# A change to a kernel

A Trainium2 kernel in raw Bass. Each change is traced through the code before it is run; then its result is given, and at the end why.

## The inputs

The reference program's inputs, by name, type and shape:

~~~text
L0_attn_x: float32 [16, 256, 128]
L0_attn_in_proj_w: float32 [772, 128]
L0_attn_conv_w: float32 [512, 4]
L0_attn_conv_b: float32 [512]
L0_attn_dt_bias: float32 [4]
L0_attn_A_log: float32 [4]
L0_attn_D: float32 [4]
L0_attn_norm_w: float32 [256]
L0_attn_out_proj_w: float32 [128, 256]
L0_attn_ln_w: float32 [128]
L0_attn_ln_b: float32 [128]
L0_ffn_w_q: float32 [128, 512]
L0_ffn_w_k: float32 [128, 512]
L0_ffn_w_gate: float32 [128, 64]
L0_ffn_value_experts: float32 [8, 8, 128, 64]
L0_ffn_output_experts: float32 [8, 8, 64, 128]
L1_attn_Wq: float32 [128, 128]
L1_attn_bq: float32 [128]
L1_attn_Wk: float32 [128, 128]
L1_attn_bk: float32 [128]
L1_attn_Wv: float32 [128, 128]
L1_attn_bv: float32 [128]
L1_attn_gamma: float32 [128]
L1_attn_beta: float32 [128]
L1_ffn_phi: float32 [128, 64, 32]
L1_ffn_W: float32 [64, 128, 128]
L1_ffn_b: float32 [64, 128]
~~~

## The kernel

This version passes the check below. Parts that the changes do not touch are left out, as marked.

~~~python
from contextlib import ExitStack
import concourse.bass as bass
from concourse import mybir
F32 = mybir.dt.float32
F32R = mybir.dt.float32r
BF16 = mybir.dt.bfloat16
I32 = mybir.dt.int32
ALU = mybir.AluOpType
ACT = mybir.ActivationFunctionType
AX = mybir.AxisListType
NB, L, D = 16, 256, 128
P = 128
C = L // P
NH, HD = 4, 64
DI = NH * HD
NCH = (DI + 2 * D) // P
TAPS = 4
EPS = 1e-5
HB, DH, NE = 8, 64, 8
# ... lines 20 to 26 left out
SHIFT = 0.21
NX, NS = 64, 32
S = NX * NS
SB = S // P
XB = P // NS
TT = NB * C
BK, BB = 4, NB // 4
RSQRT_SEED = float(0x5F3759DF)
RSQRT_STEPS = 3
RSQRT_OPS = 3 + 4 * RSQRT_STEPS
# ... lines 37 to 39 left out
def wait(eng, sem, value):
    if not isinstance(value, int) or value > 0:
        eng.wait_ge(sem, value)
def newton(pool, wait_apart, done, k, source, var, scale, eps, v, h, y, t):
    wait_apart(pool, source)
    pool.tensor_scalar(v[:], var, scale, eps, ALU.mult, ALU.add).then_inc(done, 1)
    wait_apart(pool, (done, k + 1))
    pool.tensor_scalar(h[:], v[:], -0.5, None, ALU.mult).then_inc(done, 1)
    pool.tensor_scalar(y[:].bitcast(I32), v[:].bitcast(I32), -0.5, RSQRT_SEED,
                       ALU.mult, ALU.add).then_inc(done, 1)
    for s in range(RSQRT_STEPS):
# ... lines 51 to 55 left out
        pool.tensor_scalar(t[:], t[:], 1.5, None, ALU.add).then_inc(done, 1)
# ... lines 57 to 74 left out
def token_blocks(nc, kept, x, xT, in_wT, conv_w, conv_b, dt_bias, A_log, Dh, norm_w, out_wT, ln_w, ln_b,
# ... lines 76 to 78 left out
    with ExitStack() as ctx:
        def sb(name, shape, dt=F32):
            return ctx.enter_context(nc.sbuf_tensor(name, [P] + shape, dt))
        def sem(name):
            return kept.enter_context(nc.semaphore(name))
        id_f = sb("id_f", [P])
# ... lines 85 to 91 stand in the diff
        hof = sb("hof", [P])
        hof_n = sb("hof_n", [P])
        h16 = sb("h16", [HL])
        rot_s = sb("rot_s", [P])
        cos_s = sb("cos_s", [L])
# ... lines 97 to 103 stand in the diff
        cw = sb("cw", [NCH, TAPS])
        cb = sb("cb", [NCH])
# ... lines 106 to 111 left out
        wq_f = sb("wq_f", [HB * DH])
        wk_f = sb("wk_f", [HB * DH])
# ... lines 114 to 122 left out
        veL = sb("veL", [NE, HB * DH], F32R)
        oe = sb("oe", [HP, NE, D])
        x_all = oe[:, :, :, :].rearrange("p a e d -> p (a e d)")
        idfold = sb("idfold", [HB * NE])
        numbers = sb("numbers", [HB, NE])
        number = sb("number", [HB])
        pick = sb("pick", [HP, 2, DH], BF16)
        wl = sb("wl", [3 * D])
        bq_s = sb("bq_s", [1])
        bk_s = sb("bk_s", [1])
# ... lines 133 to 144 stand in the diff
        xt_in = sb("xt_in", [2, L])
        x_in = sb("x_in", [2, C, D])
# ... lines 147 to 151 left out
        btok = sb("btok", [P])
        gm = sb("gm", [C, P])
# ... lines 154 to 167 stand in the diff
        ra = sb("ra", [C, D])
        na = sb("na", [C, D])
# ... lines 170 to 173 left out
        eg = sb("eg", [C, HB, NE])
        g = sb("g", [C, HB, NE])
        gx = sb("gx", [C, HB])
        geq = sb("geq", [C, HB, NE])
# ... lines 178 to 181 left out
        vals = sb("vals", [C, HB, DH])
        r3 = sb("r3", [2, 2, 3])
        pr = ve_f[:, 2048:3584].rearrange("p (q s a n) -> p q s a n", q=2, s=2, a=3)
        pt = sb("pt", [2, 2, 3, P])
# ... lines 186 to 192 left out
        x2 = sb("x2", [2, C, D])
        x2T = sb("x2T", [2, L])
        gl = wk_f[:, :].rearrange("p (a n) -> p a n", a=2)
        ks = sb("ks", [1])
        km = sb("km", [1])
        kmh = sb("kmh", [HL])
        ql = sb("ql", [2, L])
# ... lines 200 to 208 left out
        rc2 = sb("rc2", [C, D])
        ncn = sb("ncn", [C, D])
# ... lines 211 to 214 left out
        bank = [ctx.enter_context(nc.psum_tensor(f"bk{i}", [P, C, 512], F32)) for i in (0, 2)]
        ps_v = bank
# ... lines 217 to 221 left out
        Y, Z = NB - 2, NB - 1
        def rows_of(b):
            return ps_a[:, L:2 * L] if b == Y else ps_o[:, L:2 * L]
# ... lines 225 to 228 left out
        ready = sem("ready")
        x_all_in = sem("x_all_in")
        experts_in = sem("experts_in")
        prep = sem("prep")
        prep_act = sem("prep_act")
        dt_ps = sem("dt_ps")
        x_in_sem = [sem(f"x_in_sem{u}") for u in range(2)]
# ... lines 236 to 248 stand in the diff
                  (hof, head_of), (rot_s, rot), (cos_s, cosT), (sin_s, sinT), (w8_s, w8),
                  (out_w0, out_wT), (cw0, conv_w), (cb0, conv_b), (nw, norm_w),
# ... lines 251 to 263 left out
        def rstd_of(n):
            return nbuf[n][4]
        def stats(dve, n, src, b):
            stt, mv = nbuf[n][0], nbuf[n][1]
            for c in range(C):
                dve.bn_stats(stt[:, c, :], src[:, c, :]).then_inc(norms[n]["moments"], 1)
            for c in range(C):
                wait_both(dve, (norms[n]["moments"], 2 * C * b + c + 1))
                dve.bn_aggr(mv[:, c, :], stt[:, c, :]).then_inc(norms[n]["moments"], 1)
        def rsqrt(pool, n, b, scale, eps, source, per):
# ... lines 274 to 284 stand in the diff
            sp.dma_start(in_w[:], in_wT).then_inc(x_all_in, 16)
            sp.dma_start(x_all, xT).then_inc(x_all_in, 16)
            for dst, src in CONSTS:
                sp.dma_start(dst[:], src).then_inc(ready, 16)
            for dst, src, n in ROWS:
                sp.dma_start(dst[:], row(src, n)).then_inc(ready, 16)
            for dst, src in COLS:
                sp.dma_start(dst[:], src.rearrange("(p a) -> p a", a=1)).then_inc(ready, 16)
# ... lines 293 to 329 left out
        def _(pe):
# ... lines 331 to 428 left out
            def b_qk(b, u, hp):
# ... lines 430 to 438 left out
                mm3(bankq[:, L:2 * L], wkH[:, pe_cols], wkL[:, pe_cols], x1H[:, u, :], x1L[:, u, :]
                    ).then_inc(q["b_qk_ps"], 1)
            def b_values(b, u, e):
                if e < 2:
                    pe.wait_ge(q["b_qk"], HP * b + 2 * e + 2)
                elif e == 2:
                    pe.wait_ge(q["b_v0"], b + 1)
                else:
                    wait(pe, q["b_v"], (NE - 1) * b + e - 2)
# ... lines 448 to 450 left out
                last.then_inc(q["b_v_ps"], 1)
            def b_oht(b):
                pe.wait_ge(q["b_gate"], 7 * b + 7)
                wait(pe, q["b_x2t"], b - 1)
                pe.transpose(ps_o[:, P:2 * P], oh[:].rearrange("p c h e -> p (c h e)"), id_f[:]
                             ).then_inc(q["b_oht_ps"], 1)
            def b_scores(b, hp):
                if hp == 0:
                    wait(pe, q["b_v"], (NE - 1) * b + NE - 2)
                    pe.wait_ge(q["b_qk"], HP * (b + 1))
                else:
                    wait(pe, q["b_pt"], HB * b + 2 * hp)
# ... lines 463 to 474 left out
                last.then_inc(q["b_s_ps"], 1)
            def b_turn(b, h):
                pe.wait_ge(q["b_p"], 2 * HB * b + 2 * h + 2)
                for k in range(3):
                    last = pe.transpose(ps_v[0][:, h % 2, k * P:(k + 1) * P],
                                        pr[:, h // 2 % 2, h % 2, k, :], id_f[:])
                last.then_inc(q["b_pt_ps"], 1)
# ... lines 482 to 488 stand in the diff
                for a in range(2):
                    half = slice(64 * a, 64 * a + 64)
                    pe.matmul(ps_o[half, 0:L], vals[:, 0, 2 * hp + a, :], pt[:, hp % 2, a, 0:2, :],
                              start=True, stop=False, skip_group_check=True)
                for a in range(2):
                    half = slice(64 * a, 64 * a + 64)
                    last = pe.matmul(ps_o[half, P:L], vals[:, 1, 2 * hp + a, :], pt[:, hp % 2, a, 2, :],
                                     start=False, stop=True, skip_group_check=True)
                last.then_inc(q["b_pv"], 1)
            def b_rgb(b, hp):
                pe.wait_ge(q["b_rgs"], HP * b + hp + 1)
                if hp == 0:
                    pe.wait_ge(q["b_oht"], b + 1)
# ... lines 502 to 507 left out
            def b_choice(b, u, c):
                if c == 0:
                    pe.wait_ge(q["b_oht"], b + 1)
                if (b, c) != (Z, 1):
                    wait(pe, q["b_mo"], OUTS * b + NE * c)
                else:
                    wait(pe, q["b_pt"], HB * NB)
                rows = slice(64 * c, 64 * c + 64)
# ... lines 516 to 519 left out
            def b_start(b, u):
                wait(pe, q["b_v"], (NE - 1) * capped(b + 2))
# ... lines 522 to 801 left out
        def _(act):
            def copy(dst, src):
                return nc.scalar.activation(dst, src, ACT.Copy)
            def a_cin(b, half):
# ... lines 806 to 810 left out
                for j in range(2):
                    ch = 2 * half + j
                    nc.scalar.activation(cacc[:, ch, :], ps_a[:, j * L:(j + 1) * L], ACT.Identity,
                                         scale=cw[:, ch, TAPS - 1:TAPS], bias=cb[:, ch:ch + 1])
                copy(cin[:, 2 * half:2 * half + 2, TAPS - 1:], ps_a[:].rearrange("p (j n) -> p j n", j=2)
# ... lines 816 to 822 stand in the diff
                act.wait_ge(q["a_conv"], NCH * (TAPS - 1) * (b + 1))
                wait(act, q["a_y_ps"], b)
                nc.scalar.activation(xbc[:], cacc[:], ACT.Tanh).then_inc(q["a_th"], 1)
            def a_lx(b, c):
# ... lines 827 to 829 left out
                nc.scalar.activation(lx[:, c, :, :].rearrange("p h t -> p (h t)"), ps_a[:], ACT.Exp
                                     ).then_inc(q["a_lx"], 1)
            def a_btok(b):
                act.wait_ge(q["a_bg_ps"], b + 1)
                wait(act, q["a_st_ps"], b)
                copy(btok[:], ps_a[:, 0:P]).then_inc(q["a_btok"], 1)
                wait(act, q["a_int"], 2 * b)
                nc.scalar.activation(ep[:], ps_a[:, 3 * P:3 * P + NH], ACT.Exp).then_inc(q["a_ep"], 1)
            def a_st(b):
                act.wait_ge(q["a_st_ps"], b + 1)
                wait(act, q["a_int_ps"], b)
                copy(st[:], ps_a[:, 0:DI]).then_inc(q["a_st"], 1)
            def a_sq(b):
                act.wait_ge(q["a_yg"], b + 1)
                for c in range(C):
                    if c == 1:
                        act.wait_ge(q["a_sq"], C * b + 1)
                    nc.scalar.activation(sq[:], yg[:, c, :], ACT.Square, scale=0.5, accum_out=ssq[:, c:c + 1]
                                         ).then_inc(q["a_sq"], 1)
            def a_yt(b):
                act.wait_ge(q["a_yt_ps"], b + 1)
                wait(act, q["a_op_ps"], b)
                copy(yT[:].rearrange("p j n -> p (j n)"), ps_a[:]).then_inc(q["a_yt"], 1)
            def a_x1h(b, u):
                act.wait_ge(q["a_x1t_ps"], b + 1)
                wait(act, q["b_v_ps"], NE * (b - 1))
                wait(act, q["b_start"], b - 1)
                copy(x1H[:, u, :], ps_a[:, 0:L]).then_inc(q["a_x1h"], 1)
            def b_eg(b):
                act.wait_ge(q["b_g_ps"], b + 1)
                wait(act, q["b_gate"], 7 * b)
                nc.scalar.activation(eg[:].rearrange("p c h e -> p (c h e)"), ps_o[:, 0:P], ACT.Exp, scale=-1.0
                                     ).then_inc(q["b_eg"], 1)
            def b_qk(b, hp):
                act.wait_ge(q["b_qk_ps"], HP * b + hp + 1)
                wait(act, q["b_s_ps"], HP * b)
                copy(qk[:, hp, :, :].rearrange("p a n -> p (a n)"), ps_v[hp // 2][:, hp % 2, :]
                     ).then_inc(q["b_qk"], 1)
            def b_v0(b):
                act.wait_ge(q["b_v_ps"], NE * b + 1)
                wait(act, q["b_pv"], HP * b)
                copy(vals[:].rearrange("p c h k -> p c (h k)"), ps_v[0][:]).then_inc(q["b_v0"], 1)
            def b_oht(b, u):
                act.wait_ge(q["b_oht_ps"], b + 1)
                wait(act, q["b_m_ps"], C * (b - 1))
                copy(ohT[:, u, :], ps_o[:, P:2 * P]).then_inc(q["b_oht"], 1)
            def b_probs(b, h):
                hp, s, a = h // 2, h // 2 % 2, h % 2
                act.wait_ge(q["b_max"], 2 * HP * b + 2 * hp + 2)
                if h >= 4:
                    wait(act, q["b_pt_ps"], HB * b + h - 3)
                else:
                    wait(act, q["b_rg"], 2 * HP * b)
                sc = ps_v[0][:, a, :]
                nc.scalar.activation(pr[:, s, a, 0, :], sc[:, 0:P], ACT.Exp, bias=r3[:, s, a, 0:1],
                                     accum_out=rs[:, 0, h:h + 1]).then_inc(q["b_p"], 1)
                nc.scalar.activation(pr[:, s, a, 1:3, :].rearrange("p a b -> p (a b)"), sc[:, P:3 * P], ACT.Exp,
                                     bias=r3[:, s, a, 1:2], accum_out=rs[:, 1, h:h + 1]).then_inc(q["b_p"], 1)
            def b_pt(b, h):
                hp, s, a = h // 2, h // 2 % 2, h % 2
# ... lines 890 to 897 stand in the diff
                copy(rgS[:], rg[:, :, 2 * hp:2 * hp + 2].unsqueeze(3).to_broadcast([P, C, 2, DH])
                     ).then_inc(q["b_rgs"], 1)
            def b_rgb(b, hp):
# ... lines 901 to 903 left out
                copy(rgb[:].rearrange("p c n -> p (c n)"), ps_o[:, L:2 * L]).then_inc(q["b_rgb"], 1)
            def b_oa(b):
# ... lines 906 to 911 stand in the diff
            def c_gelu(b):
                act.wait_ge(q["c_qk_ps"], b + 1)
                wait(act, q["c_q"], b)
                wait(act, q["c_km"], 2 * b)
# ... lines 916 to 921 stand in the diff
            def c_x3t(b):
                act.wait_ge(q["c_x3t_ps"], b + 1)
                wait(act, x3_stored, 32 * b)
                copy(x3T[:], linear_of(b)[:, 0:L]).then_inc(q["c_x3t"], 1)
            act.wait_ge(ready, READY)
            nc.scalar.activation(wqH[:], wq_f[:], ACT.Copy, scale=SCALE).then_inc(prep_act, 1)
            copy(wkH[:], wk_f[:]).then_inc(prep_act, 1)
            copy(wgH[:], wg_f[:]).then_inc(prep_act, 1)
            nc.scalar.activation(ea[:], alog[:], ACT.Exp).then_inc(prep_act, 1)
            copy(id_r[:], id_f[:]).then_inc(prep_act, 1)
            act.wait_ge(prep, SOFT + 2)
            nc.scalar.activation(su[:], sa[:], ACT.Exp, scale=-1.0).then_inc(prep_act, 1)
            def slot(r, u, a, b, o, c, more):
# ... lines 935 to 942 left out
                if b:
                    b_qk(t - 1, 1)
                    b_qk(t - 1, 2)
                    b_qk(t - 1, 3)
                if a:
                    a_btok(t)
                if b:
                    b_v0(t - 1)
# ... lines 951 to 961 stand in the diff
                if b:
                    b_probs(t - 1, 0)
# ... lines 964 to 967 left out
                if b:
                    b_probs(t - 1, 1)
                    b_oht(t - 1, 1 - u)
                    b_pt(t - 1, 0)
                    b_pt(t - 1, 1)
                    b_rgs(t - 1, 0)
# ... lines 974 to 979 stand in the diff
                    b_pt(t - 1, 2)
# ... lines 981 to 986 stand in the diff
                    b_rgb(t - 1, 1)
                    b_probs(t - 1, 6)
# ... lines 989 to 992 left out
                if b:
                    b_rgb(t - 1, 2)
                    b_pt(t - 1, 6)
# ... lines 996 to 1010 left out
            copy(veH[:].rearrange("p e n -> p (e n)"), ve_f[:]).then_inc(prep_act, 1)
# ... lines 1012 to 1017 left out
                    slot(pair, u, True, True, True, True, True)
# ... lines 1019 to 1032 stand in the diff
            V = nc.vector
            def a_conv(b, half, taps=range(1, TAPS)):
                dve.wait_ge(q["a_cin"], 2 * b + half + 1)
                n0 = (TAPS - 1) * (NCH * b + 2 * half)
                for k in taps:
                    for j in range(2):
# ... lines 1039 to 1041 left out
                            wait(dve, q["a_conv"], n0 + 2 * (k - 2) + j + 1)
                        V.scalar_tensor_tensor(cacc[:, ch, :], cin[:, ch, tap:tap + L], cw[:, ch, tap:tap + 1],
# ... lines 1044 to 1050 stand in the diff
                dve.wait_ge(q["a_th"], b + 1)
                V.scalar_tensor_tensor(xbc[:], xbc[:], 1.0, cacc[:], ALU.add, ALU.mult).then_inc(q["a_xbc"], 1)
            def a_xd(b):
                dve.wait_ge(q["a_xt_ps"], b + 1)
                ps = ps_a[:].rearrange("p (c h d) -> p c h d", c=C, h=NH)
                V.tensor_tensor(xd[:], ps, dt_all[:, b * C:(b + 1) * C, :].unsqueeze(3).to_broadcast([P, C, NH, HD]), ALU.mult
                                ).then_inc(q["a_xd"], 1)
                V.tensor_tensor(xD[:], ps, d_h[:].unsqueeze(1).unsqueeze(3).to_broadcast([P, C, NH, HD]), ALU.mult
# ... lines 1059 to 1065 left out
            def a_gm(b):
                dve.wait_ge(q["a_ep"], b + 1)
                wait(dve, q["a_mx"], C * b)
                V.tensor_tensor(gm[:], ps_a[:, P:3 * P].rearrange("p (c t) -> p c t", c=C),
                                causal_s[:].unsqueeze(1).to_broadcast([P, C, P]), ALU.mult).then_inc(q["a_gm"], 1)
            def a_int(b):
                dve.wait_ge(q["a_int_ps"], b + 1)
                dve.wait_ge(q["a_ep"], b + 1)
                V.tensor_tensor(inter[:], ps_a[:, DI:2 * DI].rearrange("p (h d) -> p h d", h=NH),
                                ep[:].unsqueeze(2).to_broadcast([P, NH, HD]), ALU.mult).then_inc(q["a_int"], 1)
                dve.wait_ge(q["a_int"], 2 * b + 1)
# ... lines 1077 to 1088 stand in the diff
                dve.wait_ge(norms["rms"]["rstd"], RSQRT_OPS * (b + 1))
                dve.wait_ge(q["a_op_ps"], b + 1)
                for c in range(C):
                    V.scalar_tensor_tensor(ra[:, c, :], ps_a[:, c * D:(c + 1) * D], V_r[:, c:c + 1], x_in[:, u, c, :],
                                           ALU.mult, ALU.add).then_inc(q["a_r"], 1)
# ... lines 1094 to 1100 stand in the diff
                dve.wait_ge(q["a_n"], 2 * b + 1)
                dve.wait_ge(q["a_xb"], b + 1)
                V.tensor_tensor(na[:], na[:], xb[:], ALU.add).then_inc(q["a_n"], 1)
                dve.wait_ge(q["a_n"], 2 * b + 2)
                stats(dve, "ln2", na, b)
            def a_ln2(b):
                wait(dve, q["a_x1t_ps"], b)
                dve.wait_ge(norms["ln2"]["rstd"], RSQRT_OPS * (b + 1))
                for c in range(C):
                    ins = V.tensor_scalar(x1[:, c, :], na[:, c, :], nbuf["ln2"][1][:, c, 0:1],
                                          rstd_of("ln2")[:, c:c + 1], ALU.subtract, ALU.mult)
                ins.then_inc(q["a_x1"], 1)
            def a_x1l(b, u):
                dve.wait_ge(q["a_x1h"], b + 1)
                V.tensor_tensor(x1L[:, u, :], ps_a[:, 0:L], x1H[:, u, :].bitcast(F32), ALU.subtract
                                ).then_inc(q["a_x1l"], 1)
            def b_gate(b):
                k = 7 * b
                n = q["b_gate"]
                dve.wait_ge(q["b_eg"], b + 1)
                V.tensor_scalar(eg[:], eg[:], 1.0, None, ALU.add).then_inc(n, 1)
# ... lines 1122 to 1127 stand in the diff
                                ).then_inc(n, 1)
                wait(dve, n, k + 4)
                V.tensor_tensor(geq[:], geq[:], w8_s[:].unsqueeze(1).unsqueeze(1).to_broadcast([P, C, HB, NE]),
# ... lines 1131 to 1134 left out
                V.tensor_tensor(oh[:], geq[:], g2[:].unsqueeze(3).to_broadcast([P, C, HB, NE]), ALU.is_equal
                                ).then_inc(n, 1)
            def b_v(b, e):
                if e == 1:
                    wait_both(dve, (q["b_v_ps"], NE * b + 2), (q["b_v0"], b + 1), (q["b_gate"], 7 * b + 7))
                else:
                    wait_both(dve, (q["b_v_ps"], NE * b + e + 1), (q["b_v"], (NE - 1) * b + e - 1))
                V.copy_predicated(vals[:], oh[:, :, :, e:e + 1].bitcast(I32).to_broadcast([P, C, HB, DH]),
                                  ps_v[e % 2][:].rearrange("p c (h k) -> p c h k", h=HB)).then_inc(q["b_v"], 1)
            def b_max(b, hp):
                n, k, s = q["b_max"], 2 * HP * b + 2 * hp, hp % 2
                dve.wait_ge(q["b_s_ps"], HP * b + hp + 1)
                if hp >= 2:
                    wait(dve, q["b_p"], 2 * HB * b + 4 * (hp - 2) + 4)
# ... lines 1149 to 1152 left out
            def b_rg(b, hp):
                n, k = q["b_rg"], 2 * HP * b + 2 * hp
                heads = slice(2 * hp, 2 * hp + 2)
                dve.wait_ge(q["b_p"], 2 * HB * b + 4 * hp + 4)
# ... lines 1157 to 1159 left out
                V.tensor_tensor(rg[:, :, heads], rg[:, :, heads], gx[:, :, heads], ALU.mult).then_inc(n, 1)
# ... lines 1161 to 1165 left out
            def b_mo(b, u, c, e):
# ... lines 1167 to 1172 left out
                V.scalar_tensor_tensor(mo[:, n % MO, :, :].rearrange("p a n -> p (a n)"), chosen_of(b, c), float(NE - e),
                                       oT[:, u, c, :, :].rearrange("p a n -> p (a n)"), ALU.is_equal, ALU.mult
                                       ).then_inc(q["b_mo"], 1)
            def b_rows(b):
                return rows_of(b).rearrange("p (c d) -> p c d", c=C)
# ... lines 1178 to 1189 stand in the diff
                V.tensor_tensor(vl[:], linear_of(b)[:, 0:L].rearrange("p (c d) -> p c d", c=C),
                                bv_s[:].unsqueeze(1).to_broadcast([P, C, D]), ALU.add).then_inc(q["c_v"], 1)
            def c_qr(b):
                n, k = q["c_qr"], 2 * b
                dve.wait_ge(q["c_rot_ps"], b + 1)
                V.tensor_tensor(t1[:], linear_of(b)[:].rearrange("p (a n) -> p a n", a=2),
                                sin_s[:].unsqueeze(1).to_broadcast([P, 2, L]), ALU.mult).then_inc(n, 1)
                wait(dve, n, k + 1)
                dve.wait_ge(q["c_t2"], b + 1)
                wait(dve, q["c_out_ps"], b)
                V.tensor_tensor(qr[:], t1[:], t2[:], ALU.add).then_inc(n, 1)
            def c_kv(b):
                dve.wait_ge(q["c_kv_ps"], b + 1)
                wait(dve, q["c_out_ps"], b)
                V.tensor_tensor(kv[:], linear_of(b)[:, L:L + D], hof_n[:], ALU.mult).then_inc(q["c_kv"], 1)
            def c_res(b, u):
                dve.wait_ge(q["c_out_ps"], b + 1)
# ... lines 1207 to 1211 left out
                V.tensor_tensor(rc[:], linear_of(b)[:, 0:L].rearrange("p (c h e) -> p c h e", c=C, h=HL),
                                zr[:].unsqueeze(3).to_broadcast([P, C, HL, WL]), ALU.mult).then_inc(q["c_res"], 1)
                dve.wait_ge(q["c_res"], 2 * b + 1)
                V.tensor_tensor(rc2[:], rc[:].rearrange("p c h e -> p c (h e)"), x2[:, u, :, :], ALU.add
                                ).then_inc(q["c_res"], 1)
                dve.wait_ge(q["c_res"], 2 * b + 2)
                stats(dve, "lnC", rc2, b)
# ... lines 1219 to 1225 stand in the diff
                dve.wait_ge(q["c_n"], 3 * b + 2)
                V.tensor_tensor(n2[:], n2[:], xc[:], ALU.add).then_inc(q["c_n"], 1)
                dve.wait_ge(q["c_n"], 3 * b + 3)
                stats(dve, "lnD", n2, b)
            def c_x3(b):
                dve.wait_ge(norms["lnD"]["rstd"], RSQRT_OPS * (b + 1))
                wait(dve, x3_stored, 32 * b)
                for c in range(C):
                    ins = V.tensor_scalar(x3[:, c, :], n2[:, c, :], nbuf["lnD"][1][:, c, 0:1],
# ... lines 1235 to 1238 left out
            V.tensor_copy(negb[:], negb_f[:]).then_inc(prep, 1)
# ... lines 1240 to 1243 left out
            for j in range(2):
                V.tensor_scalar(out_w[:, j, :], out_w0[:, j, :], nw[:, j:j + 1], 0.5, ALU.mult, ALU.mult).then_inc(prep, 1)
            V.memset(cin[:, :, 0:TAPS - 1], 0.0).then_inc(prep, 1)
            V.tensor_tensor(idfold[:], id_f[:, 0:64], id_f[:, 64:128], ALU.add).then_inc(prep, 1)
            dve.wait_ge(prep, 10)
            V.tensor_tensor(numbers[:], idfold[:].rearrange("p (h e) -> p h e", h=HB),
                            w8_s[:].unsqueeze(1).to_broadcast([P, HB, NE]), ALU.mult).then_inc(prep, 1)
            dve.wait_ge(prep, 11)
            V.tensor_reduce(number[:], numbers[:], AX.X, ALU.add).then_inc(prep, 1)
            dve.wait_ge(prep, 12)
            V.tensor_copy(pick[:], number[:].rearrange("p (a b) -> p a b", a=HP).unsqueeze(3)
                          .to_broadcast([P, HP, 2, DH])).then_inc(prep, 1)
# ... lines 1256 to 1261 left out
            V.tensor_tensor(sv[:], ps_a[:, 0:TT * NH].rearrange("p (n h) -> p n h", h=NH),
                            dtb[:].unsqueeze(1).to_broadcast([P, TT, NH]), ALU.add).then_inc(prep, 1)
            dve.wait_ge(prep, SOFT + 1)
            V.scalar_tensor_tensor(sa[:], sv[:], -1.0, sv[:], ALU.mult, ALU.max).then_inc(prep, 1)
            dve.wait_ge(prep_act, PREP_ACT - 1)
            V.tensor_scalar(sd[:], su[:], 2.0, None, ALU.add).then_inc(prep, 1)
            dve.wait_ge(prep, SOFT + 3)
            V.reciprocal(sd[:], sd[:]).then_inc(prep, 1)
            dve.wait_ge(prep, SOFT + 4)
            V.tensor_tensor(sd[:], sd[:], su[:], ALU.mult).then_inc(prep, 1)
            dve.wait_ge(prep, SOFT + 5)
            V.tensor_tensor(s2[:], sd[:], sd[:], ALU.mult).then_inc(prep, 1)
            dve.wait_ge(prep, SOFT + 6)
            V.tensor_scalar(sp[:], s2[:], 1.0 / (2 * LOG1P_TERMS + 1), None, ALU.mult).then_inc(prep, 1)
            at = 7
            for k in range(LOG1P_TERMS - 1, 0, -1):
                dve.wait_ge(prep, SOFT + at)
                V.scalar_tensor_tensor(sp[:], sp[:], 1.0 / (2 * k + 1), s2[:], ALU.add, ALU.mult).then_inc(prep, 1)
                at += 1
            dve.wait_ge(prep, SOFT + at)
            V.scalar_tensor_tensor(sp[:], sp[:], 1.0, sd[:], ALU.add, ALU.mult).then_inc(prep, 1)
            V.tensor_scalar(sv[:], sv[:], 0.0, None, ALU.max).then_inc(prep, 1)
            dve.wait_ge(prep, SOFT + at + 2)
            V.scalar_tensor_tensor(dt_all[:], sp[:], 2.0, sv[:], ALU.mult, ALU.add).then_inc(prep, 1)
# ... lines 1286 to 1290 left out
            def slot(r, u, a, b, o, c, more):
                t = 2 * r + u
                if isinstance(t, int) and t == 0:
                    dve.wait_ge(prep_act, PREP_ACT)
                    V.tensor_tensor(veL[:].rearrange("p e n -> p (e n)"), ve_f[:],
                                    veH[:].rearrange("p e n -> p (e n)").bitcast(F32), ALU.subtract).then_inc(prep, 1)
# ... lines 1297 to 1307 left out
                if o:
                    b_mo(t - 2, u, 0, 1)
# ... lines 1310 to 1316 stand in the diff
                    a_int(t)
                if o:
                    b_mo(t - 2, u, 0, 2)
                if b:
                    b_v(t - 1, 3)
                if o:
                    b_mo(t - 2, u, 0, 3)
                if b:
                    b_v(t - 1, 4)
                if a:
                    a_y(t)
# ... lines 1328 to 1335 stand in the diff
                    c_v(t - 3)
                if b:
                    b_max(t - 1, 0)
# ... lines 1339 to 1357 left out
                    c_res(t - 3, 1 - u)
                if o:
# ... lines 1360 to 1365 stand in the diff
                    a_ln1(t)
                if o:
                    b_mo(t - 2, u, 1, 0)
                if more:
                    a_sz(t + 1)
                if b:
# ... lines 1372 to 1377 stand in the diff
                if c:
                    c_ln(t - 3)
# ... lines 1380 to 1434 left out
            b_res(Y)
            b_mo(Z, 1, 0, 6)
            b_mo(Z, 1, 0, 7)
            b_mo(Z, 1, 1, 0)
# ... lines 1439 to 1458 stand in the diff
            c_kv(Z)
# ... lines 1460 to 1465 stand in the diff
        @block.gpsimd
        def _(pool):
            G = nc.gpsimd
            def a_am(b):
                for c in range(C):
                    wait(pool, q["a_seg_ps"], C * b)
                    G.affine_select(out=am[:, c, :, :], in_=a_all[:, b * C + c, :].unsqueeze(2).to_broadcast([P, NH, P]),
                                    compare_op=ALU.is_ge, fill=0.0, base=0, pattern=[[0, NH], [1, P]],
                                    channel_multiplier=-1).then_inc(q["a_am"], 1)
            def a_mx(b):
                pool.wait_ge(q["a_gm"], b + 1)
                pool.wait_ge(q["a_lx"], C * (b + 1))
                wait(pool, q["a_y_ps"], b)
# ... lines 1479 to 1490 stand in the diff
                                ).then_inc(q["a_xb"], 1)
            def c_turn(b):
                pool.wait_ge(q["c_q"], b + 1)
                wait(pool, q["c_qr"], 2 * b)
                G.tensor_tensor(t2[:], ql[:], cos_s[:].unsqueeze(1).to_broadcast([P, 2, L]), ALU.mult
                                ).then_inc(q["c_t2"], 1)
            def c_km(b):
                wait_both(pool, (q["c_g"], 2 * (b + 1)), (q["c_out_ps"], b))
                G.tensor_scalar(km[:], ks[:], 1.0 / L, SHIFT, ALU.mult, ALU.add).then_inc(q["c_km"], 1)
                wait_both(pool, (q["c_km"], 2 * b + 1))
                G.tensor_scalar(kmh[:], h16[:], km[:], None, ALU.mult).then_inc(q["c_km"], 1)
            pool.wait_ge(ready, READY)
            pool.wait_ge(prep, SOFT + LOG1P_TERMS + 10)
            def slot(r, u, a, b, o, c, more):
                t = 2 * r + u
                if c:
                    rsqrt(pool, "lnB", t - 3, 1.0, EPS, norms["lnB"]["moments"], 2 * C)
# ... lines 1508 to 1513 left out
                if more:
# ... lines 1515 to 1522 stand in the diff
                    rsqrt(pool, "lnC", t - 3, 1.0, 1e-12, norms["lnC"]["moments"], 2 * C)
                if a:
                    rsqrt(pool, "ln2", t, 1.0, EPS, norms["ln2"]["moments"], 2 * C)
                if c:
                    rsqrt(pool, "lnD", t - 3, 1.0, EPS, norms["lnD"]["moments"], 2 * C)
# ... lines 1528 to 1545 left out
def soft_experts(nc, kept, x3_dram, x3T_dram, x3_stored, phi, W, b_exp, ident, out):
# ... lines 1547 to 1549 left out
    with ExitStack() as ctx:
        def sb(name, shape, dt=F32):
            return ctx.enter_context(nc.sbuf_tensor(name, [P] + shape, dt))
        def sem(name):
            return kept.enter_context(nc.semaphore(name))
# ... lines 1555 to 1564 left out
        s2 = sb("d_s2", [2, P])
# ... lines 1566 to 1569 left out
        bias = sb("e_bias", [SB, D])
# ... lines 1571 to 1608 left out
        def _(sp):
# ... lines 1610 to 1669 left out
            b_rows = b_exp.rearrange("(s j e) -> j s e", j=XB, e=D)
# ... lines 1671 to 1714 left out
        def _(pe):
# ... lines 1716 to 1815 left out
        def _(act):
# ... lines 1817 to 1908 left out
        def _(dve):
# ... lines 1910 to 1997 left out
        def _(pool):
            G = nc.gpsimd
# ... lines 2000 to 2018 left out
            def biased(b, v, q4):
                wait_apart(pool, (loads[v], (W_LOADS if v < 2 else 0) + 16 * (q4 + 1)))
                for half in range(2):
                    rows = slice(SB // 2 * half, SB // 2 * (half + 1))
                    G.tensor_tensor(yb[:, v, rows, :], yb[:, v, rows, :], bias[:, rows, :], ALU.add
                                    ).then_inc(e["y"], 1)
            def moments(b, u):
# ... lines 2026 to 2104 left out
~~~

## The check

Each version is built for the chip and then run in the instruction-level simulator with its race detector on. The run must end, and the outputs must be finite and agree with the reference within bounds. A version can fail by a data race, a semaphore race, a deadlock, NaN or inf, wrong values, a read of memory that it has not written, or a refusal by the build. The simulator fills memory that was never written with NaN and refuses most reads of bytes that still belong to an earlier tile. The race detector takes semaphore waits and drains, with what follows from them, as order. Queue order serves between TensorE's matmuls and transposes, except in the row-tile case below; on another engine it does not order a compute instruction's write after an earlier compute instruction's read, whatever the distance. It also counts as data races, when nothing orders them, two engines on one PSUM bank and 32-partition quadrant, reads included; two matmuls from different row tiles of one tiling mode into one bank and quadrant; and two Pool instructions in which different Q7 cores both read or both write the same 16 partitions, the cores being counted from each operand's start partition. A wait on an engine's compute instruction covers its earlier compute instructions. Most reads of SBUF or PSUM bytes last written under another tensor's name are refused, padding included.

## Change 1, to the kernel above

~~~diff
--- before.py
+++ after.py
@@ -85,7 +85,6 @@
         id_b = sb("id_b", [P], BF16)
         id_r = sb("id_r", [P], F32R)
         causal_s = sb("causal_s", [P])
-        negb_f = sb("negb_f", [3, P])
         negb = sb("negb", [3, P], BF16)
         low_s = sb("low_s", [P])
         upp_s = sb("upp_s", [P])
@@ -97,7 +96,6 @@
         sin_s = sb("sin_s", [L])
         w8_s = sb("w8_s", [NE])
         in_w = sb("in_w", [2 * DI + 2 * D + NH])
-        out_w0 = sb("out_w0", [2, D])
         out_w = sb("out_w", [2, D])
         cw0 = sb("cw0", [NCH, TAPS])
         cb0 = sb("cb0", [NCH])
@@ -133,12 +131,6 @@
         bv_s = sb("bv_s", [D])
         gam = sb("gam", [D])
         bet = sb("bet", [D])
-        sv = sb("sv", [TT, NH])
-        sa = sb("sa", [TT, NH])
-        su = sb("su", [TT, NH])
-        sd = sb("sd", [TT, NH])
-        s2 = sb("s2", [TT, NH])
-        sp = sb("sp", [TT, NH])
         ea = sb("ea", [NH])
         dt_all = sb("dt_all", [TT, NH])
         a_all = sb("a_all", [TT, NH])
@@ -154,14 +146,20 @@
         am = sb("am", [C, NH, P])
         lx = sb("lx", [C, NH, P])
         mx = sb("mx", [C, NH, P])
+        lx_flat = lx[:, :, :, :].rearrange("p c h t -> p (c h t)")
+        mx_flat = mx[:, :, :, :].rearrange("p c h t -> p (c h t)")
+        sv, sa, su, sd, s2, sp = (lx_flat[:, TT * NH * i:TT * NH * (i + 1)].rearrange("p (n h) -> p n h", h=NH)
+                                  for i in range(6))
+        negb_f = mx_flat[:, 0:3 * P].rearrange("p (k n) -> p k n", k=3)
+        out_w0 = mx_flat[:, 3 * P:3 * P + 2 * D].rearrange("p (j d) -> p j d", j=2)
         ep = sb("ep", [NH])
         xst = sb("xst", [NH, HD])
         st = sb("st", [DI])
         inter = sb("inter", [NH, HD])
         tz = sb("tz", [C, DI])
-        sz = sb("sz", [C, DI])
+        sz = tz
         ya = sb("ya", [C, DI])
-        yg = sb("yg", [C, DI])
+        yg = ya
         sq = sb("sq", [DI])
         ssq = sb("ssq", [C])
         yT = sb("yT", [2, L])
@@ -236,13 +234,16 @@
         names = """a_xbc_ps a_cin a_conv a_th a_xbc a_z_ps a_tz a_sz a_am a_seg_ps a_lx a_mx a_xt_ps a_xd
             a_bg_ps a_btok a_ep a_gm a_xst a_st_ps a_st a_int_ps a_int a_y_ps a_y a_yg a_sq a_yt_ps a_yt
             a_op_ps a_r a_xb a_n a_x1t_ps a_x1h a_x1l a_x1
-            b_g_ps b_eg b_gate b_oht_ps b_oht b_qk_ps b_qk b_v_ps b_v0 b_v b_vg b_s_ps b_max b_p b_pt_ps b_pt
+            b_g_ps b_eg b_gate b_oht_ps b_oht b_qk_ps b_qk b_v_ps b_v0 b_v b_s_ps b_max b_p b_pt_ps b_pt
             b_pv b_rg b_rgs b_rgb_ps b_rgb b_ot b_m_ps b_mo b_oe b_oa b_oat_ps b_x2t_ps b_x2t b_start
             c_qk_ps c_g c_km c_q c_v_ps c_v c_rot_ps c_qr c_t2 c_krt_ps c_kr c_kv_ps c_kv c_out_ps c_z c_res c_n
             c_x3t_ps c_x3t c_x3""".split()
         q = {n: sem(n) for n in names}
-        norms = {n: {k: sem(f"{n}_{k}") for k in ("moments", "rstd", "rows")}
-                 for n in ("rms", "ln1", "ln2", "lnB", "lnC", "lnD")}
+        norms = {n: {k: sem(f"{n}_{k}") for k in ks.split()}
+                 for n, ks in (("rms", "rstd"), ("ln1", "moments rstd shift rows"), ("ln2", "moments rstd"),
+                               ("lnB", "moments rstd shift rows"), ("lnC", "moments rstd shift rows"),
+                               ("lnD", "moments rstd"))}
+        nb = {n: sb(f"{n}_b", [C]) for n in ("ln1", "lnB", "lnC")}
         nbuf = {n: (sb(f"{n}_st", [C, 6]), sb(f"{n}_mv", [C, 2]), sb(f"{n}_v", [C]), sb(f"{n}_h", [C]),
                     sb(f"{n}_y", [C]), sb(f"{n}_t", [C])) for n in norms}
         CONSTS = [(id_f, ident), (causal_s, causal), (negb_f, neg_blocks), (low_s, strict_low), (upp_s, upper),
@@ -274,11 +275,15 @@
             _, _, v, h, y, t = nbuf[n]
             newton(pool, wait_both, norms[n]["rstd"], RSQRT_OPS * b, (source, per * b + per), var_of(n), scale, eps,
                    v, h, y, t)
-        def scale_rows(dve, n, src, dst, b):
-            wait(dve, norms[n]["rstd"], RSQRT_OPS * (b + 1))
+        def shift(dve, n, b):
+            dve.wait_ge(norms[n]["rstd"], RSQRT_OPS * (b + 1))
+            dve.scalar_tensor_tensor(nb[n][:], nbuf[n][1][:, :, 0], -1.0, rstd_of(n)[:], ALU.mult, ALU.mult
+                                     ).then_inc(norms[n]["shift"], 1)
+        def scale_rows(act, n, src, dst, b):
+            act.wait_ge(norms[n]["shift"], b + 1)
             for c in range(C):
-                dve.tensor_scalar(dst[:, c, :], src[:, c, :], nbuf[n][1][:, c, 0:1], rstd_of(n)[:, c:c + 1],
-                                  ALU.subtract, ALU.mult).then_inc(norms[n]["rows"], 1)
+                nc.scalar.activation(dst[:, c, :], src[:, c, :], ACT.Identity, scale=rstd_of(n)[:, c:c + 1],
+                                     bias=nb[n][:, c:c + 1]).then_inc(norms[n]["rows"], 1)
         block = ctx.enter_context(nc.Block())
         @block.sync
         def _(sp):
@@ -482,7 +487,7 @@
             def b_pv(b, hp):
                 pe.wait_ge(q["b_pt"], HB * b + 2 * hp + 2)
                 if hp == 0:
-                    pe.wait_ge(q["b_vg"], C * (b + 1))
+                    pe.wait_ge(q["b_v"], (NE - 1) * (b + 1))
                     pe.wait_ge(q["b_oht"], b + 1)
                 else:
                     wait(pe, q["b_ot"], HP * b + hp)
@@ -816,7 +821,7 @@
                      ).then_inc(q["a_cin"], 1)
             def a_tz(b):
                 act.wait_ge(q["a_z_ps"], b + 1)
-                wait(act, q["a_sz"], b)
+                wait(act, q["a_yg"], b)
                 nc.scalar.activation(tz[:].rearrange("p c n -> p (c n)"), ps_a[:], ACT.Tanh, scale=0.5
                                      ).then_inc(q["a_tz"], 1)
             def a_th(b):
@@ -890,8 +895,10 @@
                 act.wait_ge(q["b_pt_ps"], HB * b + h + 1)
                 if hp >= 2:
                     wait(act, q["b_pv"], HP * b + hp - 1)
-                copy(pt[:, s, a, :, :].rearrange("p a b -> p (a b)"), ps_v[0][:, a, 0:3 * P]
-                     ).then_inc(q["b_pt"], 1)
+                nc.scalar.activation(pt[:, s, a, 0:2, :].rearrange("p a b -> p (a b)"), ps_v[0][:, a, 0:2 * P], ACT.Copy,
+                                     scale=gx[:, 0, h:h + 1])
+                nc.scalar.activation(pt[:, s, a, 2, :], ps_v[0][:, a, 2 * P:3 * P], ACT.Copy, scale=gx[:, 1, h:h + 1]
+                                     ).then_inc(q["b_pt"], 1)
             def b_rgs(b, hp):
                 act.wait_ge(q["b_rg"], 2 * HP * b + 2 * hp + 2)
                 wait(act, q["b_rgb_ps"], HP * b + hp)
@@ -906,6 +913,12 @@
                 act.wait_ge(q["b_oe"], OUTS * (b + 1))
                 wait(act, q["b_oat_ps"], b)
                 copy(oa[:], ps_u).then_inc(q["b_oa"], 1)
+            def b_x2(b, u):
+                scale_rows(act, "lnB", rows_of(b).rearrange("p (c d) -> p c d", c=C), x2[:, u, :, :], b)
+            def a_na(b):
+                scale_rows(act, "ln1", ra, na, b)
+            def c_ncn(b):
+                scale_rows(act, "lnC", rc2, ncn, b)
             def b_x2t(b, u):
                 act.wait_ge(q["b_x2t_ps"], b + 1)
                 copy(x2T[:, u, :], rows_of(b)).then_inc(q["b_x2t"], 1)
@@ -916,6 +929,9 @@
                 nc.scalar.activation(gl[:, 0, :], linear_of(b)[:, 0:L], ACT.Gelu, bias=bq_s[:]).then_inc(q["c_g"], 1)
                 nc.scalar.activation(gl[:, 1, :], linear_of(b)[:, L:2 * L], ACT.Gelu, bias=bk_s[:],
                                      accum_out=ks[:]).then_inc(q["c_g"], 1)
+            def c_q(b):
+                wait(act, q["c_out_ps"], b)
+                nc.scalar.activation(ql[:], gl[:], ACT.Copy, bias=SHIFT).then_inc(q["c_q"], 1)
             def c_kr(b):
                 act.wait_ge(q["c_krt_ps"], b + 1)
                 copy(kr[:].rearrange("p c d -> p (c d)"), linear_of(b)[:, 0:L]).then_inc(q["c_kr"], 1)
@@ -951,11 +967,13 @@
                 if a:
                     a_st(t)
                 if c:
+                    b_x2(t - 3, 1 - u)
                     b_x2t(t - 3, 1 - u)
                 if a:
                     a_sq(t)
                 if c:
                     c_gelu(t - 3)
+                    c_q(t - 3)
                 if more:
                     a_cin(t + 1, 0)
                     a_cin(t + 1, 1)
@@ -974,6 +992,8 @@
                     b_probs(t - 1, 2)
                     b_rgb(t - 1, 0)
                     b_probs(t - 1, 3)
+                if a:
+                    a_na(t)
                 if more:
                     a_tz(t + 1)
                 if b:
@@ -981,6 +1001,9 @@
                     b_pt(t - 1, 3)
                     b_probs(t - 1, 4)
                     b_probs(t - 1, 5)
+                if c:
+                    c_ncn(t - 3)
+                if b:
                     b_rgs(t - 1, 1)
                     b_pt(t - 1, 4)
                     b_pt(t - 1, 5)
@@ -1019,14 +1042,20 @@
             slot(NB // 2 - 1, 0, True, True, True, True, True)
             slot(NB // 2 - 1, 1, True, True, True, True, False)
             slot(NB // 2, 0, False, True, True, True, False)
+            b_x2(Y, 0)
             b_x2t(Y, 0)
             c_gelu(Y)
+            c_q(Y)
             b_oa(Z)
             c_kr(Y)
+            b_x2(Z, 1)
             b_x2t(Z, 1)
             c_gelu(Z)
+            c_q(Z)
+            c_ncn(Y)
             c_kr(Z)
             c_x3t(Y)
+            c_ncn(Z)
             c_x3t(Z)
         @block.vector
         def _(dve):
@@ -1044,7 +1073,6 @@
                                                cacc[:, ch, :], ALU.mult, ALU.add).then_inc(q["a_conv"], 1)
             def a_sz(b):
                 dve.wait_ge(q["a_tz"], b + 1)
-                wait(dve, q["a_yg"], b)
                 V.scalar_tensor_tensor(sz[:].rearrange("p c n -> p (c n)"), tz[:].rearrange("p c n -> p (c n)"), 1.0,
                                        ps_a[:], ALU.add, ALU.mult).then_inc(q["a_sz"], 1)
             def a_xbc(b):
@@ -1077,12 +1105,12 @@
                 V.tensor_tensor(xD[:, 1, :, :], xD[:, 1, :, :], inter[:], ALU.add).then_inc(q["a_int"], 1)
             def a_y(b):
                 dve.wait_ge(q["a_y_ps"], b + 1)
+                wait(dve, q["a_sq"], C * b)
+                wait(dve, q["a_yt_ps"], b)
                 dve.wait_ge(q["a_int"], 2 * b + 2)
                 V.tensor_tensor(ya[:].rearrange("p c n -> p (c n)"), ps_a[:], xD[:].rearrange("p c h d -> p (c h d)"),
                                 ALU.add).then_inc(q["a_y"], 1)
                 dve.wait_ge(q["a_y"], b + 1)
-                wait(dve, q["a_sq"], C * b)
-                wait(dve, q["a_yt_ps"], b)
                 V.tensor_tensor(yg[:], ya[:], sz[:], ALU.mult).then_inc(q["a_yg"], 1)
             def a_res(b, u):
                 V_r = rstd_of("rms")
@@ -1094,7 +1122,6 @@
                 dve.wait_ge(q["a_r"], C * (b + 1))
                 stats(dve, "ln1", ra, b)
             def a_ln1(b):
-                scale_rows(dve, "ln1", ra, na, b)
                 dve.wait_ge(norms["ln1"]["rows"], C * (b + 1))
                 V.tensor_tensor(na[:], na[:], lnw[:].unsqueeze(1).to_broadcast([P, C, D]), ALU.mult
                                 ).then_inc(q["a_n"], 1)
@@ -1122,6 +1149,7 @@
                 wait(dve, n, k + 1)
                 V.reciprocal(g[:], eg[:]).then_inc(n, 1)
                 wait(dve, n, k + 2)
+                wait(dve, q["b_pt"], HB * b)
                 V.tensor_reduce(gx[:], g[:], AX.X, ALU.max).then_inc(n, 1)
                 wait(dve, n, k + 3)
                 V.tensor_tensor(geq[:], g[:], gx[:].unsqueeze(3).to_broadcast([P, C, HB, NE]), ALU.is_equal
@@ -1178,12 +1206,6 @@
             def b_res(b):
                 dve.wait_ge(q["b_oat_ps"], b + 1)
                 stats(dve, "lnB", b_rows(b), b)
-            def b_x2(b, u):
-                scale_rows(dve, "lnB", b_rows(b), x2[:, u, :, :], b)
-            def c_q(b):
-                dve.wait_ge(q["c_g"], 2 * (b + 1))
-                wait(dve, q["c_out_ps"], b)
-                V.tensor_scalar(ql[:], gl[:], SHIFT, None, ALU.add).then_inc(q["c_q"], 1)
             def c_v(b):
                 dve.wait_ge(q["c_v_ps"], b + 1)
                 wait(dve, q["c_kv_ps"], b)
@@ -1219,7 +1241,6 @@
                 V.tensor_tensor(xc[:], x2[:, u, :, :], bet[:].unsqueeze(1).to_broadcast([P, C, D]), ALU.add
                                 ).then_inc(q["c_n"], 1)
             def c_ln(b):
-                scale_rows(dve, "lnC", rc2, ncn, b)
                 dve.wait_ge(norms["lnC"]["rows"], C * (b + 1))
                 V.tensor_tensor(n2[:], ncn[:], gam[:].unsqueeze(1).to_broadcast([P, C, D]), ALU.mult
                                 ).then_inc(q["c_n"], 1)
@@ -1310,7 +1331,7 @@
                 if b:
                     b_v(t - 1, 1)
                 if c:
-                    b_x2(t - 3, 1 - u)
+                    shift(dve, "lnB", t - 3)
                 if b:
                     b_v(t - 1, 2)
                 if a:
@@ -1328,8 +1349,6 @@
                 if b:
                     b_v(t - 1, 5)
                     b_v(t - 1, 6)
-                if c:
-                    c_q(t - 3)
                 if b:
                     b_v(t - 1, 7)
                 if c:
@@ -1360,6 +1379,8 @@
                     b_mo(t - 2, u, 0, 6)
                 if b:
                     b_max(t - 1, 1)
+                if a:
+                    shift(dve, "ln1", t)
                 if o:
                     b_mo(t - 2, u, 0, 7)
                 if a:
@@ -1372,6 +1393,8 @@
                     b_ot(t - 1, 1 - u, 0)
                 if o:
                     b_mo(t - 2, u, 1, 1)
+                if c:
+                    shift(dve, "lnC", t - 3)
                 if b:
                     b_max(t - 1, 2)
                     b_rg(t - 1, 1)
@@ -1439,20 +1462,19 @@
             b_mo(Z, 1, 1, 1)
             b_mo(Z, 1, 1, 2)
             b_mo(Z, 1, 1, 3)
-            b_x2(Y, 0)
+            shift(dve, "lnB", Y)
             b_mo(Z, 1, 1, 4)
             b_mo(Z, 1, 1, 5)
             b_mo(Z, 1, 1, 6)
             b_mo(Z, 1, 1, 7)
-            c_q(Y)
             c_v(Y)
             c_qr(Y)
             b_res(Z)
             c_kv(Y)
             rsqrt(dve, "lnB", Z, 1.0, EPS, norms["lnB"]["moments"], 2 * C)
             c_res(Y, 0)
-            b_x2(Z, 1)
-            c_q(Z)
+            shift(dve, "lnB", Z)
+            shift(dve, "lnC", Y)
             c_v(Z)
             c_ln(Y)
             c_qr(Z)
@@ -1460,6 +1482,7 @@
             c_res(Z, 1)
             c_x3(Y)
             rsqrt(dve, "lnC", Z, 1.0, 1e-12, norms["lnC"]["moments"], 2 * C)
+            shift(dve, "lnC", Z)
             c_ln(Z)
             rsqrt(dve, "lnD", Z, 1.0, EPS, norms["lnD"]["moments"], 2 * C)
             c_x3(Z)
@@ -1479,12 +1502,6 @@
                 for c in range(C):
                     G.tensor_tensor(mx[:, c, :, :], lx[:, c, :, :], gm[:, c, :].unsqueeze(1).to_broadcast([P, NH, P]),
                                     ALU.mult).then_inc(q["a_mx"], 1)
-            def b_vg(b):
-                pool.wait_ge(q["b_v"], (NE - 1) * (b + 1))
-                for c in range(C):
-                    G.tensor_tensor(vals[:, c, :, :], vals[:, c, :, :],
-                                    gx[:, c, :].unsqueeze(2).to_broadcast([P, HB, DH]), ALU.mult
-                                    ).then_inc(q["b_vg"], 1)
             def a_xb(b, u):
                 wait(pool, q["a_n"], 2 * b)
                 G.tensor_tensor(xb[:], x_in[:, u, :, :], lnb[:].unsqueeze(1).to_broadcast([P, C, D]), ALU.add
@@ -1515,8 +1532,6 @@
                     a_am(t + 1)
                 if a:
                     rsqrt(pool, "rms", t, 1.0 / DI, EPS, q["a_sq"], C)
-                if b:
-                    b_vg(t - 1)
                 if a:
                     rsqrt(pool, "ln1", t, 1.0, EPS, norms["ln1"]["moments"], 2 * C)
                 if c:
~~~

### Trace

1. Hunks in order.
- `negb_f`, `out_w0`, `sv` to `sp` lose their own tensors and become views of `lx` and `mx`; `sz = tz`, `yg = ya`.
- `b_vg` goes; `shift` semaphores appear for ln1, lnB, lnC, and new buffers `nb[n]` of [P, 2].
- `scale_rows` moves from VectorE to ScalarE as Identity with scale and bias; `shift` is a new VectorE op.
- `b_pv` waits on `b_v`; `a_tz` waits on `a_yg`; `b_pt` scales by `gx`.
- New ScalarE functions `b_x2`, `a_na`, `c_ncn`, `c_q` are placed in the slots and the tail.
- `a_sz` loses a wait, `a_y` has its waits moved up, `b_gate` gains one on `b_pt`.
- VectorE loses `b_x2`, `c_q` and the row scaling; Pool loses `b_vg`.

2. Views over `lx` and `mx`. TT = 16*2 = 32, so each softplus view is 32*4 = 128 floats and six take 768 of the 2*4*128 = 1024 in `lx`. In `mx`, 384 + 256 = 640 of 1024. Can `a_lx(0)` or `a_mx(0)` overwrite them early? Pool opens with `pool.wait_ge(prep, SOFT + LOG1P_TERMS + 10)`, beyond the step `dt_all` that reads `sp` and `sv` last, and `a_mx` comes after it on Pool. The segment product behind `a_lx` needs `a_am`, also from Pool; its matmul lines are left out, but `a_am` waits on `a_seg_ps`, which ties the two. The first readers read bytes written under the same tensor. These views hold.

3. Semaphores. Norms had 6*3 = 18; now 1+4+2+4+4+2 = 17, and `b_vg` is gone. No removed key (`rms` moments and rows, `ln2` rows, `lnD` rows) is used in the printed lines: `rms` takes its source from `q["a_sq"]`.

4. `sz = tz`. For b = 1, `a_tz(1)` waits `a_yg >= 1`, which is the last read of the old `sz`. `a_sz(1)` then works in place after `a_tz >= 2`. In slot t VectorE issues `a_y(t)` before ScalarE's `a_tz(t+1)` needs it, and `a_sz(t+1)` comes later. No cycle.

5. `yg = ya`. `a_y(b)` overwrites the old `yg`, read by ScalarE's `a_sq` and by the PE transposes. `wait(dve, q["a_sq"], C * b)` and `wait(dve, q["a_yt_ps"], b)` now precede the first write; for b = 5 the values are 10 and 5. The gate in place waits `a_y >= b+1`. Closed.

6. `shift` and `nb`. It forms -mean*rstd, and Identity gives src*rstd - mean*rstd, the old value. Does `shift(ln1, b)` overwrite `nb` while ScalarE reads it? `a_ln1(b-1)` waits `rows >= C*b`, and `c_ln` does the same for lnC. For lnB, `c_res(b-1)` waits `c_out_ps`, which follows `c_gelu(b-1)` on ScalarE, behind `b_x2(b-1)`. In the tail, `c_v(Y)` stands between `shift(dve, "lnB", Y)` and `b_res(Z)`.

7. `b_x2` on ScalarE reads the `ps_o` bank. Could PE write there? `shift(lnB, t-3)` follows `b_v(t-1, 1)`, which waits `b_gate >= 7*(t-1)+7`, so the gate product and `b_eg` are over. PE's `b_oht(t-1)` waits `b_x2t >= t-2`, and `b_x2t(t-3)` follows `b_x2(t-3)` on ScalarE. The bank is guarded on both sides.

8. `b_pt` with `gx`. Blocks 0:2 of `pt` pair with `vals[:, 0]` and block 2 with `vals[:, 1]` in `b_pv`, so scaling by `gx[:, 0, h]` and `gx[:, 1, h]` moves the factor across the product correctly. The write of `gx` in `b_gate(b)` waits `b_pt >= HB*b`, 8 for b = 1, the previous token block's reads. The first activation has no increment, but the second one's covers it. Per-partition scales are [P, 1] operands, which ScalarE takes.

9. `a_na` and `c_ncn`. Each writes a buffer that VectorE read one block earlier. The `shift` wait covers those earlier VectorE instructions. `b_pv` waits `b_v >= 7*(b+1)`, the last predicated copy.

10. `c_q`. The old VectorE version began with `dve.wait_ge(q["c_g"], 2 * (b + 1))`, which went with the block. The new one is `wait(act, q["c_out_ps"], b)` followed by `nc.scalar.activation(ql[:], gl[:], ACT.Copy, bias=SHIFT)`. Just before it on the same queue, `c_gelu` writes `gl[:, 0, :]` and `gl[:, 1, :]`, each incrementing `c_g`. Does anything order this read after those writes?

11. Run b = 0: `wait(act, q["c_out_ps"], 0)` emits nothing. The sequence is Gelu, Gelu, Copy back to back, with `gl` half 1 still possibly in flight at the Copy. For b = 5 the wait is `c_out_ps >= 5`, reached by block 4's output, which says nothing of block 5's Gelus. For Z = 15 it is 15, again the block before.

12. Might another wait between them help? In the slot `c_gelu(t - 3)` and `c_q(t - 3)` are adjacent, as are `c_gelu(Y)`, `c_q(Y)` and `c_gelu(Z)`, `c_q(Z)` in the tail. Nobody waits on `c_g` for ScalarE's sake; Pool's `c_km` waits on it, but `c_q` does not wait on `c_km`. The Trainium skill's VectorE page reports that without a semaphore a same-engine read after write can be stale, a ScalarE accumulator used as the next scale included. The detector counts waits and drains as order, with queue order serving between compute instructions on TensorE only, and there except in the row-tile case. The read of `gl` is therefore unordered with its writes.

13. `ql` itself: PE and Pool read it, and `c_out_ps >= b` follows `c_qr`, which follows `c_t2`, so its overwrite is ordered. Only the `gl` read stands open.

14. Weighing. Aliases, `nb`, banks and `gx` are each held by a wait. The missing `c_g` wait is present on every schedule, from block 0 onward, and no cycle or build refusal appears in the printed lines. The forecast is a data race on `gl` between the Gelu writes and the Copy on ScalarE.

Verdict before the run: it fails with a data race (chance of passing: 6 in 100).

### Result

The version failed with a data race.

~~~text
RaceCondition: Single-core race (core 0)
READ(wk_f) without proper synchronization with prior op WRITE(wk_f) which is Activation instruction #184, but this READ is only synchronized with Activation instructions through #182.
Prior Instruction I-6896 : ACT Activation wait:S[c_qk_ps]>=1 out=[dt.float32@wk_f_set:[[512, 128], [1, 256]]] in=[dt.float32@ps_c_set:[[512, 128], [1, 256]], dt.float32@bq_s_set:[[1, 128], [1, 1]], 1, 0] func=ActivationFunctionType.Gelu  update:S[c_g]++1
Current Instruction I-6898 : ACT Activation out=[dt.float32@ql_set:[[512, 128], [1, 512]]] in=[dt.float32@wk_f_set:[[512, 128], [1, 512]], 0.21, 1, 0] func=ActivationFunctionType.Copy  update:S[c_q]++1
~~~

## Trying a fix

Steps 10 to 12 found this fault. The message's `wk_f` is the storage under `gl`; ACT #184, I-6896, is the first Gelu, with `c_g` as its increment, and I-6898 is the Copy of `c_q`, synchronized only through #182. The repair is the lost wait for `2 * (b + 1)` on `c_g`.

~~~diff
--- before.py
+++ after.py
@@ -931,4 +931,5 @@
                                      accum_out=ks[:]).then_inc(q["c_g"], 1)
             def c_q(b):
+                act.wait_ge(q["c_g"], 2 * (b + 1))
                 wait(act, q["c_out_ps"], b)
                 nc.scalar.activation(ql[:], gl[:], ACT.Copy, bias=SHIFT).then_inc(q["c_q"], 1)
~~~

Both Gelus of block b raise `c_g`, so the count is 2 * (b + 1) exactly when both halves of `gl` are written, and the Copy then reads them in order. The Gelus stand before the wait on the same queue, so no cycle arises. The remaining risk is a second fault that the first report hid, such as an unguarded write of `na`, `ncn` or `x2` by the row scaling now on ScalarE, or of `nb`. The other hand-overs traced appear closed. Chance of passing: 77 in 100.

The patched version passed the check.

The run confirms that the missing `c_g` wait was the one fault the check finds. It does not show behaviour on a chip, where the patched version was not run. The patch cures the fault: the Copy starts after both Gelus have completed. It gives up only the overlap of the Copy with the Gelus' completion and keeps the whole change.

## Why change 1 failed

The deciding rule is the check's: waits and drains count as order, and queue order serves between TensorE's matmuls and transposes, except in the row-tile case, not between compute instructions on ScalarE. Before the change `c_q` ran on VectorE and began with `dve.wait_ge(q["c_g"], 2 * (b + 1))`. On a chip, the Trainium skill's VectorE page reports stale same-engine reads on VectorE, and for a ScalarE accumulator output used as the next op's `scale`. By analogy the Copy may read part of `gl` stale, but no run here shows it.

The trace in hindsight. The forecast was right. Steps 10 to 12 decided it, and the message confirms them at b = 0.

Step 9 is true but brief: VectorE read `na` and `ncn` one block earlier, as it says. It does not mention that `a_na` and `c_ncn` also read this block's `ra` and `rc2`, which VectorE writes before `shift`, so the `shift` wait covers them too.

Step 2 gives a wrong reason: `a_am` waits on `a_seg_ps` of the block before, which keeps `am` from being overwritten early, and does not make the segment product wait for `a_am`. That order lies in the left-out matmul lines behind `a_lx`. Step 7 says that `b_x2` reads the `ps_o` bank, but `rows_of(Y)` lies in `ps_a`, and its argument covers only the calls in the slots, not those for Y and Z in the tail. It also rests on a left-out `b_g_ps` producer. Steps 6 and 13 rest on left-out PE lines for what comes before `c_out_ps`. The patched version, which differs from the failing one by one wait, settles the doubts on aliases, `nb`, the `ps_o` bank and `gx` for the check.

To carry over. When an op moves onto the engine that produces its input, check that the wait on the producer's semaphore moved with it, or that other waits or drains give the same order. Outside TensorE, adjacency on one queue does not order the read after the write for the check.
